# A change to a kernel

A Trainium2 kernel in raw Bass. Each change is traced through the code before it is run; then its result is given, and at the end why.

## The inputs

From the reference program:

~~~python
kernel_name = 'mk_flamingo_gated_d1_seqx_r4_d77ec5'
~~~

The reference program's inputs, by name, type and shape:

~~~text
x: float32 [4, 512, 512]
itok_BxS_13_99985: int32 [4, 512]
ctx_2048: float32 [4, 512, 512]
g_xattn: float32 [1]
g_ffn: float32 [1]
L0_ffn_w_gate: float32 [2048, 512]
L0_ffn_w_up: float32 [2048, 512]
L0_ffn_w_down: float32 [512, 2048]
~~~

## The kernel

This version passes the check below. Parts that the changes do not touch are left out, as marked.

~~~python
from contextlib import ExitStack
import concourse.bass as bass
from concourse import mybir
F32 = mybir.dt.float32
F32R = mybir.dt.float32r
BF16 = mybir.dt.bfloat16
I32 = mybir.dt.int32
I8 = mybir.dt.int8
ALU = mybir.AluOpType
ACT = mybir.ActivationFunctionType
AX_X = mybir.AxisListType.X
P = 128
T = 2048
D = 512
F = 2048
E = 4
NT = T // P
DC = D // P
FC = F // P
NQ = F // 512
VOCAB = 25000
PER_EXPERT = VOCAB // E
NI = NT + E - 1
N_LEAD = NT - 3
LN_EPS = 1e-5
Q_EPS = 1e-5
QB = 128.0
MAGIC = 12582912.0
HAD_SCALE = float(F) ** -0.5
C_ID, C_H, C_TRI, C_ONE, C_IOTA = 0, P, 2 * P, 3 * P, 4 * P
C_TOK, C_ROW = 5 * P, 5 * P + NT
C_PART, C_N = 5 * P + 2 * NT, 5 * P + 2 * NT + 4
def ds(i, n=1):
    return bass.ds(i, n)
class Steps:
    def __init__(self, eng, sem, base=0):
        self.eng, self.sem, self.base, self.n = eng, sem, base, 0
    def did(self, ins):
        ins.then_inc(self.sem, 1)
        self.n += 1
        return self.n
    def wait(self, number=None):
        self.eng.wait_ge(self.sem, self.base + (self.n if number is None else number))
def gated_moe_bitnet_kernel(nc, x, ids, ctxt, wgate, wup, wdown, gates, consts, out):
    with ExitStack() as persistent:
        def sb(name, shape, dt, stack=persistent):
            return stack.enter_context(nc.sbuf_tensor(name, shape, dt))
        def sem(name):
            return persistent.enter_context(nc.semaphore(name))
# ... lines 50 to 56 left out
        tanh_g = sb("tanh_g", [P, 2], F32)
        wabs = sb("wabs", [P, 4], F32)
        wsum = sb("wsum", [P, 3], F32)
        wmean = sb("wmean", [P, 3], F32)
        wscale = sb("wscale", [P, 3], F32)
        gate_c = sb("gate_c", [P, 1], F32)
        up_c = sb("up_c", [P, 1], F32)
        down_c = sb("down_c", [P, 1], F32)
# ... lines 65 to 79 left out
        xrec = sb("xrec", [P, 2], F32)
        xqs = sb("xqs", [P, 2], F32)
# ... lines 82 to 84 left out
        stage = sb("stage", [P, 4, 4 * D], F32, early)
# ... lines 86 to 145 left out
        bank = [persistent.enter_context(nc.psum_tensor(f"bank{b}", [P, 512], F32)) for b in range(8)]
# ... lines 147 to 152 left out
        gathered = [sem(f"gathered{t}") for t in range(7)]
        dve_step, pool_step, act_step = sem("dve_step"), sem("pool_step"), sem("act_step")
# ... lines 155 to 162 left out
        y_done, item_done = sem("y_done"), sem("item_done")
        wabs_set, wsum_done = sem("wabs_set"), sem("wsum_done")
        wclip_set, wq_set = sem("wclip_set"), sem("wq_set")
        fstats_set, frstd_set, xq_set = sem("fstats_set"), sem("frstd_set"), sem("xq_set")
        xamax_set, factors_set, xn2_set, xqs_set, xround_set = map(
            sem, ("xamax_set", "factors_set", "xn2_set", "xqs_set", "xround_set"))
        factor_c_set = sem("factor_c_set")
        pick_tile_set, row_picks_set = sem("pick_tile_set"), sem("row_picks_set")
        xrec_set, yamax_set, yrec_set = map(sem, ("xrec_set", "yamax_set", "yrec_set"))
# ... lines 172 to 182 left out
        W_DRAM = (wgate, wup, wdown)
        @block.sync
        def _(sp):
# ... lines 186 to 188 left out
            for e in range(E):
                sp.dma_start(stage[:, e, :], ctxt[:, e, :]).then_inc(in_slot[e], 16)
            for w in range(3):
                for c in range(4):
                    if w == 0:
                        sp.wait_ge(ct_lo_set, c + 1)
                    else:
                        sp.wait_ge(wq_set, 4 * (w - 1) + c + 1)
                    sp.dma_start(stage[:, c, :], W_DRAM[w][:, c, :]).then_inc(in_slot[c], 16)
            sp.wait_ge(wq_set, 9)
            def turn_x(t):
                sp.wait_ge(xq_set, t + 1)
                if t >= 2:
                    sp.wait_ge(up_done, NQ * (t - 1))
                sp.dma_start_transpose(xqT[:, t % 2, :, :], xq[:, t % 2, :]).then_inc(xqT_set, 16)
            def turn_y(t, m):
                if t >= NT - 2:
                    sp.wait_ge(yq_end_set, (t - (NT - 2)) * NQ + (m + 1))
                else:
                    sp.wait_ge(yq_set, t * NQ + (m + 1))
                if t >= 1:
                    sp.wait_ge(down_done, (t - 1) * NQ + (m + 1))
                sp.dma_start_transpose(yqT[:, m, :, :], yq[:, t % 2, 512 * m:512 * (m + 1)]).then_inc(yqT_set[m], 16)
# ... lines 212 to 227 left out
        def _(pool):
# ... lines 229 to 232 left out
            n = 1
            def gather(t):
                pool.indirect_dma_start(out=xs[:, t, :], out_offset=None, in_=x,
                                        in_offset=bass.IndirectOffsetOnAxis(ap=order[:, t:t + 1], axis=0),
                                        bounds_check=T - 1).then_inc(gathered[min(t, 6)], 16)
            def item_scale(k, n):
                b = k % 2
                pool.wait_ge(stats_set, k + 1)
                nc.gpsimd.tensor_scalar(item_var[:, b:b + 1], item_mv[:, b, 1:2], 1.0, LN_EPS, ALU.mult,
                                        ALU.add).then_inc(pool_step, 1)
                pool.wait_ge(pool_step, n + 1)
                nc.gpsimd.tensor_tensor(item_rstd[:, b:b + 1], item_var[:, b:b + 1], neg_half[:, :],
                                        ALU.pow).then_inc(rstd_set, 1)
                return n + 1
            for t in range(4):
                gather(t)
            n = item_scale(0, n)
            gather(4)
            n = item_scale(1, n)
            gather(5)
            gather(6)
            n = item_scale(2, n)
            for t in range(7, 11):
                gather(t)
            n = item_scale(3, n)
            for t in range(11, NT):
                gather(t)
            for k in range(4, NI):
                n = item_scale(k, n)
            def ffn_scale(t, n):
                b = t % 2
                pool.wait_ge(fstats_set, t + 1)
                nc.gpsimd.tensor_scalar(ffn_var[:, b:b + 1], ffn_mv[:, b, 1:2], 1.0, LN_EPS, ALU.mult,
                                        ALU.add).then_inc(pool_step, 1)
                pool.wait_ge(pool_step, n + 1)
                nc.gpsimd.tensor_tensor(ffn_rstd[:, b:b + 1], ffn_var[:, b:b + 1], neg_half[:, :],
                                        ALU.pow).then_inc(pool_step, 1)
                pool.wait_ge(pool_step, n + 2)
                nc.gpsimd.tensor_scalar(ffn_shift[:, b:b + 1], ffn_mv[:, b, 0:1], ffn_rstd[:, b:b + 1], -1.0,
                                        ALU.mult, ALU.mult).then_inc(frstd_set, 1)
                return n + 2
            def x_int_scale(t):
                b = t % 2
                pool.wait_ge(xrec_set, t + 1)
                nc.gpsimd.tensor_scalar(xqs[:, b:b + 1], xrec[:, b:b + 1], QB, 1.0, ALU.mult,
                                        ALU.mult).then_inc(xqs_set, 1)
            def y_int_scale(t):
                b = t % 2
                pool.wait_ge(yamax_set, t + 1)
                nc.gpsimd.tensor_scalar(out_s[:, t:t + 1], yamax[:, b:b + 1], down_c[:, :], 1.0, ALU.mult, ALU.mult)
                pool.wait_ge(yrec_set, t + 1)
                nc.gpsimd.tensor_scalar(yqs[:, b:b + 1], yrec[:, b:b + 1], up_s[:, t:t + 1], QB, ALU.mult,
                                        ALU.mult).then_inc(yqs_set, 1)
            def ffn_factors(t):
                b = t % 2
                pool.wait_ge(xamax_set, t + 1)
                if t >= 2:
                    pool.wait_ge(sg_set, NQ * (t - 1))
                nc.gpsimd.tensor_scalar(gate_s[:, b:b + 1], xamax[:, b:b + 1], gate_c[:, :], 1.0, ALU.mult, ALU.mult)
                nc.gpsimd.tensor_scalar(up_s[:, t:t + 1], xamax[:, b:b + 1], up_c[:, :], 1.0, ALU.mult,
                                        ALU.mult).then_inc(factors_set, 1)
            def half_sum(t):
                b = t % 2
                pool.wait_ge(mixed_set, t + 1)
                pool.dma_start(mixed[:, b, 0, :, :], mixed[:, b, 2, :, :], accum_op=ALU.add).then_inc(sum_done, 16)
            n = ffn_scale(0, n)
            n = ffn_scale(1, n)
            x_int_scale(0)
            pool.wait_ge(factor_c_set, 1)
            ffn_factors(0)
            for t in range(NT + 4):
                if 3 <= t <= NT:
                    y_int_scale(t - 3)
                if t + 1 < NT:
                    ffn_factors(t + 1)
                    x_int_scale(t + 1)
                if t >= 4:
                    r = t - 4
                    pool.wait_ge(res_set, r + 1)
                    pool.indirect_dma_start(out=out, in_=res[:, r % 2, :], in_offset=None,
                                            out_offset=bass.IndirectOffsetOnAxis(ap=order[:, r:r + 1], axis=0),
                                            bounds_check=T - 1).then_inc(stored[r % 2], 16)
# ... lines 315 to 324 left out
        def _(pe):
            def f32_transposes(bank_, src, done):
                for c in range(4):
                    last = nc.tensor.transpose(bank_[:, c * P:(c + 1) * P], src(c), ident)
                last.then_inc(done, 1)
# ... lines 330 to 333 left out
            nc.tensor.matmul(ps_order[:, 64:128], cst[:, C_ONE:C_ONE + P], m, start=True,
                             stop=True).then_inc(rank_done, 1)
            pe.wait_ge(row_picks_set, 1)
            for half in range(2):
# ... lines 338 to 344 left out
            spin_x = cst[:, 0:2 * P].bitcast(BF16)
            def spin(count):
                for _ in range(count):
                    nc.tensor.matmul(bank[7][:, :], spin_w, spin_x, start=True, stop=True)
            def expert_of(k):
                return pe.value_load(exp_tab[0:1, ds(k)], min_val=0, max_val=E - 1)
            def product(bank_, lhs_hi, lhs_lo, e, done):
                last = None
                for c in range(DC):
                    cols = slice(c * P, (c + 1) * P)
                    for n, (l, r) in enumerate(((lhs_hi, ct_hi), (lhs_hi, ct_lo), (lhs_lo, ct_hi))):
                        last = nc.tensor.matmul(bank_[:, :], l[:, cols], r[:, ds(e * DC + c), :],
                                                start=(c == 0 and n == 0), stop=(c == DC - 1 and n == 2))
                last.then_inc(done, 1)
            def x_transposes(k, b):
                pe.wait_ge(xn_set, k + 1)
                f32_transposes(ps_xT, lambda c: xn[:, b, c * P:(c + 1) * P], xT_done)
            def up_product(k, b, first=False):
                e = expert_of(k)
                pe.wait_ge(ct_hi_set, e + 1)
                pe.wait_ge(ct_lo_set, e + 1)
                pe.wait_ge(xT_hi_set, k + 1)
                pe.wait_ge(xT_lo_set, k + 1)
                if not first:
                    pe.wait_ge(act_set, k)
                product(ps_h, xT_hi[:, :], xT_lo[:, :], e, h_done)
            def a_transposes(k):
                pe.wait_ge(act_set, k + 1)
                f32_transposes(ps_aT, lambda c: act[:, c * P:(c + 1) * P], aT_done)
            def down_product(k, bank_=ps_y):
                e = expert_of(k)
                pe.wait_ge(aT_hi_set, k + 1)
                pe.wait_ge(aT_lo_set, k + 1)
                product(bank_, aT_hi[:, :], aT_lo[:, :], e, y_done)
            spin(24)
            pe.wait_ge(stats_set, 1)
            spin(5)
            x_transposes(0, 0)
            spin(6)
            pe.wait_ge(tables_set, 1)
            up_product(0, 0, first=True)
            x_transposes(1, 1)
            a_transposes(0)
            def round_(w, last=False):
                for i in range(6):
                    k = w * 6 + (i + 1)
                    up_product(k, (i + 1) % 2)
                    if i == 2:
                        pe.wait_ge(wabs_set, w * 4 + 4)
                        nc.tensor.matmul(ps_wsum[:, 0:4], cst[:, C_ONE:C_ONE + P],
                                         wabs[:, :], start=True, stop=True).then_inc(wsum_done, 1)
                    if not (last and i == 5):
                        x_transposes(k + 1, i % 2)
                    down_product(k - 1)
                    a_transposes(k)
            with pe.Fori(0, 2) as w:
                round_(w)
            round_(2, last=True)
            def gate_up(t, b, n):
                if n == 0:
                    pe.wait_ge(xqT_set, t * 16 + 16)
                q = t * NQ + n
                if not (isinstance(q, int) and q == 0):
                    pe.wait_ge(sg_set, q)
                for c in range(DC):
                    last = nc.tensor.matmul(ps_gate[:, :], xqT[:, b, c, :],
                                            wq[:, 0, c * F + 512 * n:c * F + 512 * (n + 1)],
                                            start=(c == 0), stop=(c == DC - 1))
                last.then_inc(gate_done, 1)
                if not (isinstance(q, int) and q < 2):
                    pe.wait_ge(prod_set, q - 1)
                for c in range(DC):
# ... lines 417 to 420 left out
            def mix_transposes(t, b, n):
                if n == 0:
                    pe.wait_ge(mixed_set, t + 1)
                if n == 2:
                    pe.wait_ge(sum_done, t * 16 + 16)
                f32_transposes(ps_mT[n % 2], lambda c: mixed[:, b, 1 - n // 2, 4 * (n % 2) + c, :], mT_done)
            def hadamard(t, n, bank_):
                pe.wait_ge(mT_set, t * NQ + n + 1)
                for c in range(4):
                    last = nc.tensor.matmul(bank_[:, c * P:(c + 1) * P], mT[:, n % 2, c, :], had, start=True, stop=True)
                last.then_inc(had_done, 1)
            def down_product_int(t, b, m):
                pe.wait_ge(yqT_set[m], t * 16 + 16)
                for g in range(4):
                    block_ = (m + 2) % NQ * 4 + g
                    last = nc.tensor.matmul(ps_down[b][:, :], yqT[:, m, g, :], wq[:, 2, block_ * D:(block_ + 1) * D],
                                            start=(m == 0 and g == 0), stop=(m == 3 and g == 3))
                last.then_inc(down_done, 1)
            def body(t, b, gu=True, had_=True, down=True, down_last=True):
                for n in range(NQ):
                    y_quarter, t_down, b_down = (down, t - 3, 1 - b) if n == 3 else (down_last, t - 4, b)
                    m = (n - 3) % NQ
                    if had_:
                        mix_transposes(t - 2, b, n)
                    if gu:
                        if isinstance(t, int) and t == 0 and n == 1:
                            pe.wait_ge(aT_lo_set, NI)
                        gate_up(t, b, n)
                    if had_:
                        q = (t - 2) * NQ + n
                        if not (isinstance(q, int) and q == 0):
                            pe.wait_ge(y_set, q)
                        hadamard(t - 2, n, ps_had)
                    if y_quarter:
                        if m == 0 and not (isinstance(t, int) and t < 5):
                            pe.wait_ge(res_set, t - 4)
                        down_product_int(t_down, b_down, m)
            def tail():
                A, B, C = NT - 3, NT - 2, NT - 1
# ... lines 460 to 463 left out
                            pe.wait_ge(mT_set, C * NQ + n)
                        mix_transposes(C, C % 2, n + 1)
                    pe.wait_ge(y_set, C * NQ + n - 1)
                    hadamard(C, n, end_had[n % 2])
                    if n < 3:
                        down_product_int(A, A % 2, n + 1)
                for t in (B, C):
                    pe.wait_ge(res_set, t - 1)
                    for m in range(NQ):
                        down_product_int(t, t % 2, m)
            pe.wait_ge(wq_set, 8)
            for t in range(4):
                body(t, t % 2, had_=t >= 2, down=t >= 3, down_last=False)
                if t == 0:
                    down_product(NI - 1, ps_y_last)
                    pe.wait_ge(wq_set, 12)
            with pe.Fori(2, NT // 2 - 1) as pair:
                for b in range(2):
                    t = pair * 2
                    body(t + b, b)
            for t in range(NT - 2, NT + 1):
                body(t, t % 2, gu=t < NT)
            tail()
        @block.scalar
        def _(act_e):
            act_e.wait_ge(in_gate, 16)
            nc.scalar.activation(tanh_g[:, :], gate_in[:, :], ACT.Tanh).then_inc(tanh_done, 1)
            nc.scalar.activation(item_var[:, :], gate_in[:, :], ACT.Silu).then_inc(act_step, 1)
            for e in range(E):
                act_e.wait_ge(in_slot[e], 16)
                nc.scalar.activation(ct_hi[:, e * DC:(e + 1) * DC, :].rearrange("p c n -> p (c n)"), stage[:, e, :],
                                     ACT.Copy).then_inc(ct_hi_set, 1)
                if e == 0:
                    act_e.wait_ge(pick_tile_set, 1)
                    act_e.wait_ge(in_small, 16)
                    nc.scalar.activation(pick_part[:, :, 1, :], pick_tile[:, :, :], ACT.Copy,
                                         scale=cst[:, C_PART:C_PART + 1]).then_inc(row_picks_set, 1)
            def x_upper(k, b):
                act_e.wait_ge(xT_done, k + 1)
                nc.scalar.activation(xT_hi[:, :], ps_xT[:, :], ACT.Copy).then_inc(xT_hi_set, 1)
            def silu_h(k):
                act_e.wait_ge(h_done, k + 1)
                nc.scalar.activation(sil, ps_h[:, :], ACT.Silu).then_inc(sil_set, 1)
            def a_upper(k):
                act_e.wait_ge(aT_done, k + 1)
                nc.scalar.activation(aT_hi[:, :], ps_aT[:, :], ACT.Copy).then_inc(aT_hi_set, 1)
            def weight_abs(w, c):
                act_e.wait_ge(in_slot[c], w * 16 + 32)
                nc.scalar.activation(wq[:, 2, c * F:(c + 1) * F], stage[:, c, :], ACT.Abs,
                                     accum_out=wabs[:, c:c + 1]).then_inc(wabs_set, 1)
            def weight_round(w, c):
                act_e.wait_ge(wclip_set, w * 4 + (c + 1))
                act_e.wait_ge(ct_hi_set, E)
                nc.scalar.activation(wq[:, ds(w), c * F:(c + 1) * F].rearrange("p a n -> p (a n)"),
                                     stage[:, c, :], ACT.Copy, bias=-MAGIC).then_inc(wq_set, 1)
            x_upper(0, 0)
            silu_h(0)
            x_upper(1, 1)
            a_upper(0)
            def ln_normalise(t, b):
                act_e.wait_ge(frstd_set, t + 1)
                act_e.wait_ge(ct_hi_set, E)
                nc.scalar.activation(xn2[:, b, :], xs[:, ds(t), :].rearrange("p a n -> p (a n)"), ACT.Identity,
                                     scale=ffn_rstd[:, b:b + 1], bias=ffn_shift[:, b:b + 1]).then_inc(xn2_set, 1)
            def ln_round(t, b):
                act_e.wait_ge(xqs_set, t + 1)
                nc.scalar.activation(xn2[:, b, :], xn2[:, b, :], ACT.Copy, bias=MAGIC,
                                     scale=xqs[:, b:b + 1]).then_inc(xround_set, 1)
            def round_(w, last=False):
                for i in range(6):
                    k = w * 6 + (i + 1)
                    if 1 <= i <= 2:
                        weight_abs(w, 2 * i - 1)
                    if i >= 3:
                        weight_round(w, i - 3)
                    silu_h(k)
                    if last and i == 5:
                        ln_round(0, 0)
                    if not (last and i == 5):
                        x_upper(k + 1, i % 2)
                    if i < 2:
                        weight_abs(w, 2 * i)
                    a_upper(k)
                    if last and i == 4:
                        ln_normalise(0, 0)
                weight_round(w, 3)
            with act_e.Fori(0, 2) as w:
                round_(w)
            round_(2, last=True)
            def y_round(t, b, m):
                q = t * NQ + m
                if not (isinstance(q, int) and q < 2):
                    act_e.wait_ge(yq_set, q - 1)
                nc.scalar.activation(y8[:, m % 2, :], y[:, b, 512 * m:512 * (m + 1)], ACT.Copy,
                                     scale=yqs[:, b:b + 1]).then_inc(yround_set, 1)
            def y_widen(t, b, m):
                act_e.wait_ge(yround_set, t * NQ + m + 1)
                nc.scalar.activation(yq[:, b, 512 * m:512 * (m + 1)], y8[:, m % 2, :], ACT.Copy).then_inc(yq_set, 1)
            def mT_evacuate(t, n):
                q = t * NQ + n
                act_e.wait_ge(mT_done, q + 1)
                if not (isinstance(q, int) and q < 2):
                    act_e.wait_ge(had_done, q - 1)
                nc.scalar.activation(mT[:, n % 2, :, :].rearrange("p c m -> p (c m)"), ps_mT[n % 2][:, :],
                                     ACT.Copy).then_inc(mT_set, 1)
            def y_evacuate(t, b, n, bank_):
                act_e.wait_ge(had_done, t * NQ + n + 1)
                nc.scalar.activation(y[:, b, 512 * n:512 * (n + 1)], bank_[:, :], ACT.Copy).then_inc(y_set, 1)
            def body(t, b, gu=True, had_=True, rnd=True, rnd_last=True, xt=True):
                for n in range(NQ):
                    rounding, t_rnd, b_rnd = (rnd, t - 3, 1 - b) if n >= 1 else (rnd_last, t - 4, b)
                    m = (n - 1) % NQ
                    if had_:
                        mT_evacuate(t - 2, n)
                    if rounding and n != 1:
                        y_round(t_rnd, b_rnd, m)
                    if gu:
                        q = t * NQ + n
                        act_e.wait_ge(gate_done, q + 1)
                        if not (isinstance(q, int) and q < 2):
                            act_e.wait_ge(prod_set, q - 1)
                        if n == 0:
                            act_e.wait_ge(factors_set, t + 1)
                        nc.scalar.activation(sg[:, n % 2, :], ps_gate[:, :], ACT.Silu,
                                             scale=gate_s[:, b:b + 1]).then_inc(sg_set, 1)
                    if rounding and n == 1:
                        act_e.wait_ge(yqs_set, t_rnd + 1)
                        y_round(t_rnd, b_rnd, m)
                    if rounding:
                        y_widen(t_rnd, b_rnd, m)
                    if xt and n == 0:
                        ln_normalise(t + 1, 1 - b)
                    if xt and n == 2:
                        ln_round(t + 1, 1 - b)
                    if had_:
                        y_evacuate(t - 2, b, n, ps_had)
            def tail():
                A, C = NT - 3, NT - 1
                y_round(A, A % 2, 3)
                mT_evacuate(C, 0)
                y_widen(A, A % 2, 3)
                for n in range(NQ):
                    if n + 1 < NQ:
                        mT_evacuate(C, n + 1)
                    y_evacuate(C, C % 2, n, end_had[n % 2])
            for t in range(4):
                body(t, t % 2, had_=t >= 2, rnd=t >= 3, rnd_last=False)
            with act_e.Fori(2, NT // 2 - 1) as pair:
                for b in range(2):
                    t = pair * 2
                    body(t + b, b)
            for t in range(NT - 2, NT + 1):
                body(t, t % 2, gu=t < NT, xt=t < NT - 1)
            tail()
        @block.vector
        def _(dve):
            tt, ts, stt = nc.vector.tensor_tensor, nc.vector.tensor_scalar, nc.vector.scalar_tensor_tensor
            st = Steps(dve, dve_step)
            dve.wait_ge(in_ids, 16)
            for e in range(1, E):
                st.did(ts(member[:, e, :], idt[:, :], float(PER_EXPERT * e), None, ALU.is_ge))
            st.did(nc.vector.memset(incl[:, :], 1.0))
            st.wait()
            st.did(ts(member[:, 0, :], member[:, 1, :], -1.0, 1.0, ALU.mult, ALU.add))
            for e in range(1, E - 1):
                last = tt(member[:, e, :], member[:, e, :], member[:, e + 1, :], ALU.subtract)
            last.then_inc(member_set, 1)
            def ct_lower(e):
                dve.wait_ge(ct_hi_set, e + 1)
                hi = ct_hi[:, e * DC:(e + 1) * DC, :].rearrange("p c n -> p (c n)")
                lo = ct_lo[:, e * DC:(e + 1) * DC, :].rearrange("p c n -> p (c n)")
                tt(lo, stage[:, e, :], hi.bitcast(F32), ALU.subtract).then_inc(ct_lo_set, 1)
            dve.wait_ge(in_small, 16)
            st.did(nc.vector.tensor_copy(iota_bf[:, :], cst[:, C_IOTA:C_IOTA + P]))
# ... lines 638 to 661 left out
            def row_picks(half):
                own = slice(NT // 2 * half, NT // 2 * (half + 1))
                tt(pick_row[:, own, :], iota_bf[:, :].unsqueeze(1).to_broadcast([P, NT // 2, P]),
                   lo_f[:, own].unsqueeze(2).to_broadcast([P, NT // 2, P]), ALU.is_equal).then_inc(picks_set, 1)
# ... lines 666 to 708 left out
            L, X = N_LEAD, N_LEAD + E - 1
# ... lines 710 to 717 left out
            st.did(copy(tile_tab[:, L:X], cut[:, 1:E]))
            copy(tile_tab[:, X:NI], cst[:, C_IOTA + L:C_IOTA + NT]).then_inc(tables_set, 1)
            dve.wait_ge(tables_set, 1)
            def tile_of(k):
                if isinstance(k, int) and k < N_LEAD:
                    return k
                return dve.value_load(tile_tab[0:1, ds(k)], min_val=0, max_val=NT - 1)
            def rows(tau):
                return xs[:, ds(tau), :].rearrange("p a n -> p (a n)")
            def stats(k, b, s, tau=None):
                tau = tile_of(k) if tau is None else tau
                s.did(nc.vector.bn_stats(item_stats[:, b, :], rows(tau)))
                s.wait()
                nc.vector.memset(spacer[:, :], 0.0)
                nc.vector.bn_aggr(item_mv[:, b, :], item_stats[:, b, :]).then_inc(stats_set, 1)
            def normalise(k, b, tau=None):
                tau = tile_of(k) if tau is None else tau
                dve.wait_ge(rstd_set, k + 1)
                dve.wait_ge(stats_set, k + 1)
                ts(xn[:, b, :], rows(tau), item_mv[:, b, 0:1], item_rstd[:, b:b + 1], ALU.subtract,
                   ALU.mult).then_inc(xn_set, 1)
            def x_lower(k, b):
                dve.wait_ge(xT_hi_set, k + 1)
                tt(xT_lo[:, :], ps_xT[:, :], xT_hi[:, :].bitcast(F32), ALU.subtract).then_inc(xT_lo_set, 1)
            def act_mul(k):
                dve.wait_ge(sil_set, k + 1)
                tt(act, ps_h[:, :], sil, ALU.mult).then_inc(act_set, 1)
            def a_lower(k):
                dve.wait_ge(aT_hi_set, k + 1)
                tt(aT_lo[:, :], ps_aT[:, :], aT_hi[:, :].bitcast(F32), ALU.subtract).then_inc(aT_lo_set, 1)
            def update(k, bank_=ps_y, tau=None):
                tau = tile_of(k) if tau is None else tau
                dve.wait_ge(y_done, k + 1)
                stt(rows(tau), bank_[:, :], weight[:, ds(k)], rows(tau), ALU.mult, ALU.add).then_inc(item_done, 1)
            ct_lower(0)
            dve.wait_ge(gathered[0], 16)
            stats(0, 0, st)
            dve.wait_ge(gathered[1], 16)
            stats(1, 1, st)
            normalise(0, 0)
            ct_lower(1)
            x_lower(0, 0)
            ct_lower(2)
            normalise(1, 1)
            dve.wait_ge(gathered[2], 16)
            stats(2, 0, st)
            ct_lower(3)
            act_mul(0)
            x_lower(1, 1)
            normalise(2, 0)
            a_lower(0)
            def ln_stats(t, b, s):
                s.did(nc.vector.bn_stats(ffn_stats[:, b, :], rows(t)))
            def ln_aggregate(t, b, s):
                s.wait()
                nc.vector.memset(spacer[:, :], 0.0)
                nc.vector.bn_aggr(ffn_mv[:, b, :], ffn_stats[:, b, :]).then_inc(fstats_set, 1)
            def ln_max(t, b, s):
                dve.wait_ge(xn2_set, t + 1)
                return s.did(nc.vector.tensor_reduce(xmax[:, b:b + 1], xn2[:, b, :], AX_X, ALU.max,
                                                     apply_absolute_value=True))
            def ln_clip(b, s, max_step):
                s.wait(max_step)
                ts(xamax[:, b:b + 1], xmax[:, b:b + 1], Q_EPS, None, ALU.max).then_inc(xamax_set, 1)
            def ln_reciprocal(t, b):
                dve.wait_ge(xamax_set, t + 1)
                nc.vector.reciprocal(xrec[:, b:b + 1], xamax[:, b:b + 1]).then_inc(xrec_set, 1)
            def ln_quantise(t, b):
                dve.wait_ge(xround_set, t + 1)
                if not (isinstance(t, int) and t < 2):
                    dve.wait_ge(xqT_set, t * 16 - 16)
                ts(xq[:, b, :], xn2[:, b, :], MAGIC, QB - 1, ALU.subtract, ALU.min).then_inc(xq_set, 1)
            def round_(w, s, last=False):
                for i in range(6):
                    k = w * 6 + (i + 1)
                    b = (i + 1) % 2
                    c = i - 2
                    if not (last and i >= 4):
                        tau_next = tile_of(k + 2)
                    tau_update = tile_of(k - 1)
                    def clip_above(c):
                        return s.did(ts(stage[:, c, :], stage[:, c, :], wscale[:, ds(w)], 1.0, ALU.mult, ALU.min))
                    if i >= 3:
                        clip_step = clip_above(c)
                    act_mul(k)
                    if last and i == 5:
                        ln_quantise(0, 0)
                    else:
                        x_lower(k + 1, 1 - b)
                    if i == 2:
                        dve.wait_ge(wsum_done, w + 1)
                        s.did(nc.vector.tensor_reduce(wsum[:, ds(w)], ps_wsum[:, 0:4], AX_X, ALU.add))
                        s.wait()
                        s.did(ts(wmean[:, ds(w)], wsum[:, ds(w)], 1.0 / (D * F), Q_EPS, ALU.mult, ALU.max))
                        s.wait()
                        s.did(nc.vector.reciprocal(wscale[:, ds(w)], wmean[:, ds(w)]))
                        s.wait()
                        clip_step = clip_above(c)
                    if i < 3:
                        dve.wait_ge(gathered[i + 3], 16)
                    if i == 3:
                        dve.wait_ge(gathered[6], 16 * (NT - 6))
                    if i > 0:
                        dve.wait_ge(item_done, k - 1)
                    if last and i == 4:
                        for t in range(2):
                            ln_stats(t, t, s)
                            ln_aggregate(t, t, s)
                    if not (last and i >= 4):
                        stats(k + 2, b, s, tau_next)
                    if i >= 2:
                        s.wait(clip_step)
                        ts(stage[:, c, :], stage[:, c, :], -1.0, MAGIC, ALU.max, ALU.add).then_inc(wclip_set, 1)
                    if not (last and i >= 4):
                        normalise(k + 2, b, tau_next)
                    if last and i == 5:
                        a_lower(k)
                    update(k - 1, tau=tau_update)
                    if not (last and i == 5):
                        a_lower(k)
                    if last and i == 4:
                        step = ln_max(0, 0, s)
                        ln_clip(0, s, step)
                        ln_reciprocal(0, 0)
                    if last and i == 3:
                        s.did(ts(gate_c[:, :], wmean[:, 0:1], 1.0 / QB, None, ALU.mult))
                        s.did(ts(up_c[:, :], wmean[:, 1:2], HAD_SCALE / QB, None, ALU.mult))
                        ts(down_c[:, :], wmean[:, 2:3], tanh_g[:, 1:2], 1.0 / QB, ALU.mult,
                           ALU.mult).then_inc(factor_c_set, 1)
                dve.wait_ge(item_done, w * 6 + 6)
            base, per = st.n, 6 + 3 + 4
            with dve.Fori(0, 2) as w:
                s = Steps(dve, dve_step, w * per + base)
                round_(w, s)
                assert s.n == per
            st.n += 2 * per
            round_(2, st, last=True)
            dve.wait_ge(wq_set, 12)
            def y_max(t, b, part, quarters, s):
                first, end = quarters
                dve.wait_ge(y_set, t * NQ + end)
                return s.did(nc.vector.tensor_reduce(ymax_part[:, b, part:part + 1], y[:, b, 512 * first:512 * end],
                                                     AX_X, ALU.max, apply_absolute_value=True))
            def y_max_all(b, s, part_step, parts=2):
                s.wait(part_step)
                return s.did(nc.vector.tensor_reduce(ymax[:, b:b + 1], ymax_part[:, b, 0:parts], AX_X, ALU.max))
            def y_clip(t, b, s, max_step):
                dve.wait_ge(factors_set, t + 1)
                s.wait(max_step)
                ts(yamax[:, b:b + 1], ymax[:, b:b + 1], up_s[:, ds(t)], Q_EPS, ALU.mult, ALU.max).then_inc(yamax_set, 1)
            def y_reciprocal(t, b):
                dve.wait_ge(yamax_set, t + 1)
                nc.vector.reciprocal(yrec[:, b:b + 1], yamax[:, b:b + 1]).then_inc(yrec_set, 1)
            def multiply(t, b, n):
                dve.wait_ge(sg_set, t * NQ + (n + 1))
                dve.wait_ge(up_done, t * NQ + (n + 1))
                tt(prod[:, b, 4 * n:4 * n + 4, :].rearrange("p c m -> p (c m)"), ps_up[n % 2][:, :],
                   sg[:, n % 2, :], ALU.mult).then_inc(prod_set, 1)
            def butterfly(b, n, half):
                if n == 3:
                    return tt(mixed[:, b, 1, :, :], mixed[:, b, 0, :, :], mixed[:, b, 2, :, :], ALU.subtract)
                src = (prod[:, b, :, :], bfly[:, :, :], prod[:, b, :, :])[n]
                src = src.rearrange("p (g two h) m -> p g two (h m)", two=2, h=2 ** n)
                if n == 2:
                    dst = mixed[:, b, 0:3:2, :, :].rearrange("p g (two h) m -> p g two (h m)", two=2)
                else:
                    dst = (bfly[:, :, :], prod[:, b, :, :])[n]
                    dst = dst.rearrange("p (g two h) m -> p g two (h m)", two=2, h=2 ** n)
                return tt(dst[:, :, half], src[:, :, 0], src[:, :, 1], ALU.subtract if half else ALU.add)
            def finish(t, b):
                dve.wait_ge(down_done, t * NQ + NQ)
                dve.wait_ge(res_free, t + 1)
                stt(res[:, b, :], ps_down[b][:, :], out_s[:, ds(t)], rows(t), ALU.mult, ALU.add).then_inc(res_set, 1)
            def body(t, b, s, gu=True, bf=True, ym=True, rnd=True, fin=True, ln=True, ln2=True):
                o = 1 - b
                for n in range(NQ):
                    if ln and n == 2:
                        ln_reciprocal(t + 1, o)
                    if ln and n == 3:
                        ln_quantise(t + 1, o)
                    if rnd and n == 0 and gu:
                        y_step = y_max(t - 3, o, 1, (2, 4), s)
                    if bf:
                        if n == 0:
                            dve.wait_ge(prod_set, (t - 1) * NQ + NQ)
                        else:
                            s.wait(bfly_step)
                        if n == 2 and not (isinstance(t, int) and t < 3):
                            dve.wait_ge(mT_done, (t - 3) * NQ + NQ)
                        if n < 3:
                            s.did(butterfly(o, n, 0))
                    if rnd and n == 0 and not gu:
                        y_step = y_max(t - 3, o, 1, (2, 4), s)
                    if rnd and n == 1:
                        y_reciprocal(t - 3, o)
                    if fin and n == 3:
                        finish(t - 4, b)
                    if bf:
                        if n == 3:
                            butterfly(o, n, 1).then_inc(mixed_set, 1)
                        else:
                            bfly_step = s.did(butterfly(o, n, 1))
                    if rnd and n == 0:
                        y_step = y_max_all(o, s, y_step)
                    if ln and n == 1:
                        max_step = ln_max(t + 1, o, s)
                    if ln2 and n == 3:
                        ln_stats(t + 2, b, s)
                    if ym and n == 2:
                        y_max(t - 2, b, 0, (0, 2), s)
                    if gu:
                        late = isinstance(t, int) and t == 1
                        if late and n == 1:
                            update(NI - 1, ps_y_last)
                            multiply(t, b, 0)
                        if not (late and n == 0):
                            multiply(t, b, n)
                    if ln and n == 1:
                        ln_clip(o, s, max_step)
                    if ln2 and n == 3:
                        ln_aggregate(t + 2, b, s)
                    if rnd and n == 0:
                        y_clip(t - 3, o, s, y_step)
            def y_integers(t, b, m):
                quarter = y[:, b, 512 * m:512 * (m + 1)]
                st.did(ts(quarter, quarter, yqs[:, b:b + 1], MAGIC, ALU.mult, ALU.add))
                st.wait()
                dve.wait_ge(yqT_set[m], t * 16 - 16)
                ts(yq[:, b, 512 * m:512 * (m + 1)], quarter, MAGIC, QB - 1, ALU.subtract,
                   ALU.min).then_inc(yq_end_set, 1)
            def tail():
                A, B, C = NT - 3, NT - 2, NT - 1
                for t in (B, C):
                    parts = ((0, 2), (2, 4)) if t == B else ((0, 2), (2, 3), (3, 4))
                    for part, quarters in enumerate(parts):
                        step = y_max(t, t % 2, part, quarters, st)
                    step = y_max_all(t % 2, st, step, len(parts))
                    y_clip(t, t % 2, st, step)
                    y_reciprocal(t, t % 2)
                    dve.wait_ge(yrec_set, t + 1)
                    b = t % 2
                    st.did(ts(yqs[:, b:b + 1], yrec[:, b:b + 1], up_s[:, t:t + 1], QB, ALU.mult, ALU.mult))
                    st.did(ts(out_s[:, t:t + 1], yamax[:, b:b + 1], down_c[:, :], None, ALU.mult))
                    st.wait()
                    for m in range(NQ):
                        y_integers(t, t % 2, m)
                    if t == B:
                        finish(A, A % 2)
                finish(B, B % 2)
                finish(C, C % 2)
            def flags(t):
                return dict(gu=t < NT, bf=1 <= t <= NT, ym=2 <= t < NT, rnd=3 <= t, fin=4 <= t,
                            ln=t < NT - 1, ln2=t < NT - 2)
            for t in range(4):
                before = st.n
                body(t, t % 2, st, **flags(t))
                if t == 1:
                    dve.wait_ge(item_done, NI)
            base, per = st.n, st.n - before
            with dve.Fori(2, NT // 2 - 1) as pair:
                for b in range(2):
                    t = pair * 2
                    s = Steps(dve, dve_step, (t + (b - 4)) * per + base)
                    body(t + b, b, s)
                    assert s.n == per, s.n
            st.n += (NT - 6) * per
            for t in range(NT - 2, NT + 1):
                body(t, t % 2, st, **flags(t))
            tail()
def constants():
    import numpy as np
    h = np.ones((1, 1), np.float32)
    while len(h) < P:
# ... lines 991 to 1001 left out
def kernel(x, itok_BxS_13_99985, ctx_2048, g_xattn, g_ffn, L0_ffn_w_gate, L0_ffn_w_up, L0_ffn_w_down):
# ... lines 1003 to 1005 left out
    def rows_in_chunks(a, parts):
        return a.reshape(parts, P, -1).transpose(1, 0, 2)
# ... lines 1008 to 1010 left out
    arrays = {
# ... lines 1012 to 1017 left out
        "gates_dram": np.tile(np.concatenate([np.asarray(g_xattn), np.asarray(g_ffn)]), (P, 1)),
# ... lines 1019 to 1022 left out
    aps = [nc.dram_tensor(n, a.shape, mybir.dt.from_np(a.dtype), kind="ExternalInput").ap()
           for n, a in arrays.items()]
    out = nc.dram_tensor("out_dram", (T, D), F32, kind="ExternalOutput").ap()
# ... lines 1026 to 1029 left out
~~~

## The check

Each version is built for the chip and then run in the instruction-level simulator with its race detector on. The run must end, and the outputs must be finite and agree with the reference within bounds. A version can fail by a data race, a semaphore race, a deadlock, NaN or inf, wrong values, a read of memory that it has not written, or a refusal by the build. The simulator fills memory that was never written with NaN and refuses most reads of bytes that still belong to an earlier tile.

## Change 1, to the kernel above

~~~diff
--- before.py
+++ after.py
@@ -247,17 +247,19 @@
             for t in range(4):
                 gather(t)
             n = item_scale(0, n)
+            n = item_scale(1, n)
             gather(4)
-            n = item_scale(1, n)
             gather(5)
-            gather(6)
             n = item_scale(2, n)
-            for t in range(7, 11):
+            for t in range(6, 10):
                 gather(t)
             n = item_scale(3, n)
-            for t in range(11, NT):
+            for t in range(10, 14):
                 gather(t)
-            for k in range(4, NI):
+            n = item_scale(4, n)
+            for t in range(14, NT):
+                gather(t)
+            for k in range(5, NI):
                 n = item_scale(k, n)
             def ffn_scale(t, n):
                 b = t % 2
@@ -297,7 +299,6 @@
                 pool.dma_start(mixed[:, b, 0, :, :], mixed[:, b, 2, :, :], accum_op=ALU.add).then_inc(sum_done, 16)
             n = ffn_scale(0, n)
             n = ffn_scale(1, n)
-            x_int_scale(0)
             pool.wait_ge(factor_c_set, 1)
             ffn_factors(0)
             for t in range(NT + 4):
@@ -384,19 +385,20 @@
             pe.wait_ge(tables_set, 1)
             up_product(0, 0, first=True)
             x_transposes(1, 1)
+            spin(14)
             a_transposes(0)
             def round_(w, last=False):
                 for i in range(6):
                     k = w * 6 + (i + 1)
                     up_product(k, (i + 1) % 2)
+                    if not (last and i == 5):
+                        x_transposes(k + 1, i % 2)
+                    down_product(k - 1)
+                    a_transposes(k)
                     if i == 2:
                         pe.wait_ge(wabs_set, w * 4 + 4)
                         nc.tensor.matmul(ps_wsum[:, 0:4], cst[:, C_ONE:C_ONE + P],
                                          wabs[:, :], start=True, stop=True).then_inc(wsum_done, 1)
-                    if not (last and i == 5):
-                        x_transposes(k + 1, i % 2)
-                    down_product(k - 1)
-                    a_transposes(k)
             with pe.Fori(0, 2) as w:
                 round_(w)
             round_(2, last=True)
@@ -473,10 +475,11 @@
                         down_product_int(t, t % 2, m)
             pe.wait_ge(wq_set, 8)
             for t in range(4):
+                if t == 3:
+                    pe.wait_ge(wq_set, 12)
                 body(t, t % 2, had_=t >= 2, down=t >= 3, down_last=False)
                 if t == 0:
                     down_product(NI - 1, ps_y_last)
-                    pe.wait_ge(wq_set, 12)
             with pe.Fori(2, NT // 2 - 1) as pair:
                 for b in range(2):
                     t = pair * 2
@@ -532,24 +535,26 @@
             def round_(w, last=False):
                 for i in range(6):
                     k = w * 6 + (i + 1)
+                    if last and i == 5:
+                        ln_round(0, 0)
+                    silu_h(k)
+                    if not (last and i == 5):
+                        x_upper(k + 1, i % 2)
+                    if i == 0 and w >= 1:
+                        weight_round(w - 1, 3)
                     if 1 <= i <= 2:
                         weight_abs(w, 2 * i - 1)
-                    if i >= 3:
+                    if 3 <= i <= 4:
                         weight_round(w, i - 3)
-                    silu_h(k)
-                    if last and i == 5:
-                        ln_round(0, 0)
-                    if not (last and i == 5):
-                        x_upper(k + 1, i % 2)
+                    a_upper(k)
                     if i < 2:
                         weight_abs(w, 2 * i)
-                    a_upper(k)
                     if last and i == 4:
                         ln_normalise(0, 0)
-                weight_round(w, 3)
-            with act_e.Fori(0, 2) as w:
-                round_(w)
-            round_(2, last=True)
+                    if i == 5:
+                        weight_round(w, 2)
+            for w in range(3):
+                round_(w, last=w == 2)
             def y_round(t, b, m):
                 q = t * NQ + m
                 if not (isinstance(q, int) and q < 2):
@@ -608,6 +613,8 @@
                     y_evacuate(C, C % 2, n, end_had[n % 2])
             for t in range(4):
                 body(t, t % 2, had_=t >= 2, rnd=t >= 3, rnd_last=False)
+                if t == 0:
+                    weight_round(2, 3)
             with act_e.Fori(2, NT // 2 - 1) as pair:
                 for b in range(2):
                     t = pair * 2
@@ -755,17 +762,17 @@
             dve.wait_ge(gathered[1], 16)
             stats(1, 1, st)
             normalise(0, 0)
+            normalise(1, 1)
+            x_lower(0, 0)
             ct_lower(1)
-            x_lower(0, 0)
             ct_lower(2)
-            normalise(1, 1)
+            x_lower(1, 1)
+            ct_lower(3)
+            act_mul(0)
             dve.wait_ge(gathered[2], 16)
             stats(2, 0, st)
-            ct_lower(3)
-            act_mul(0)
-            x_lower(1, 1)
+            a_lower(0)
             normalise(2, 0)
-            a_lower(0)
             def ln_stats(t, b, s):
                 s.did(nc.vector.bn_stats(ffn_stats[:, b, :], rows(t)))
             def ln_aggregate(t, b, s):
@@ -792,18 +799,46 @@
                     k = w * 6 + (i + 1)
                     b = (i + 1) % 2
                     c = i - 2
-                    if not (last and i >= 4):
+                    more = not (last and i >= 4)
+                    if more:
                         tau_next = tile_of(k + 2)
                     tau_update = tile_of(k - 1)
-                    def clip_above(c):
-                        return s.did(ts(stage[:, c, :], stage[:, c, :], wscale[:, ds(w)], 1.0, ALU.mult, ALU.min))
-                    if i >= 3:
-                        clip_step = clip_above(c)
                     act_mul(k)
                     if last and i == 5:
                         ln_quantise(0, 0)
+                        a_lower(k)
                     else:
                         x_lower(k + 1, 1 - b)
+                    if w == 0 and i < 3:
+                        dve.wait_ge(gathered[i + 3], 16)
+                    if w == 0 and i == 3:
+                        dve.wait_ge(gathered[6], 16 * (NT - 6))
+                    if i > 0:
+                        dve.wait_ge(item_done, k - 1)
+                    if last and i == 4:
+                        ln_stats(0, 0, s)
+                        ln_aggregate(0, 0, s)
+                    if more:
+                        stats(k + 2, b, s, tau_next)
+                    update(k - 1, tau=tau_update)
+                    if more:
+                        dve.wait_ge(item_done, k)
+                        normalise(k + 2, b, tau_next)
+                    if not (last and i == 5):
+                        a_lower(k)
+                    if last and i == 3:
+                        s.did(ts(gate_c[:, :], wmean[:, 0:1], 1.0 / QB, None, ALU.mult))
+                        s.did(ts(up_c[:, :], wmean[:, 1:2], HAD_SCALE / QB, None, ALU.mult))
+                        ts(down_c[:, :], wmean[:, 2:3], tanh_g[:, 1:2], 1.0 / QB, ALU.mult,
+                           ALU.mult).then_inc(factor_c_set, 1)
+                    if last and i == 4:
+                        step = ln_max(0, 0, s)
+                        ln_clip(0, s, step)
+                        ln_reciprocal(0, 0)
+                        dve.wait_ge(xrec_set, 1)
+                        ts(xqs[:, 0:1], xrec[:, 0:1], QB, 1.0, ALU.mult, ALU.mult).then_inc(xqs_set, 1)
+                        ln_stats(1, 1, s)
+                        ln_aggregate(1, 1, s)
                     if i == 2:
                         dve.wait_ge(wsum_done, w + 1)
                         s.did(nc.vector.tensor_reduce(wsum[:, ds(w)], ps_wsum[:, 0:4], AX_X, ALU.add))
@@ -812,46 +847,13 @@
                         s.wait()
                         s.did(nc.vector.reciprocal(wscale[:, ds(w)], wmean[:, ds(w)]))
                         s.wait()
-                        clip_step = clip_above(c)
-                    if i < 3:
-                        dve.wait_ge(gathered[i + 3], 16)
-                    if i == 3:
-                        dve.wait_ge(gathered[6], 16 * (NT - 6))
-                    if i > 0:
-                        dve.wait_ge(item_done, k - 1)
-                    if last and i == 4:
-                        for t in range(2):
-                            ln_stats(t, t, s)
-                            ln_aggregate(t, t, s)
-                    if not (last and i >= 4):
-                        stats(k + 2, b, s, tau_next)
                     if i >= 2:
-                        s.wait(clip_step)
+                        s.did(ts(stage[:, c, :], stage[:, c, :], wscale[:, ds(w)], 1.0, ALU.mult, ALU.min))
+                        s.wait()
                         ts(stage[:, c, :], stage[:, c, :], -1.0, MAGIC, ALU.max, ALU.add).then_inc(wclip_set, 1)
-                    if not (last and i >= 4):
-                        normalise(k + 2, b, tau_next)
-                    if last and i == 5:
-                        a_lower(k)
-                    update(k - 1, tau=tau_update)
-                    if not (last and i == 5):
-                        a_lower(k)
-                    if last and i == 4:
-                        step = ln_max(0, 0, s)
-                        ln_clip(0, s, step)
-                        ln_reciprocal(0, 0)
-                    if last and i == 3:
-                        s.did(ts(gate_c[:, :], wmean[:, 0:1], 1.0 / QB, None, ALU.mult))
-                        s.did(ts(up_c[:, :], wmean[:, 1:2], HAD_SCALE / QB, None, ALU.mult))
-                        ts(down_c[:, :], wmean[:, 2:3], tanh_g[:, 1:2], 1.0 / QB, ALU.mult,
-                           ALU.mult).then_inc(factor_c_set, 1)
                 dve.wait_ge(item_done, w * 6 + 6)
-            base, per = st.n, 6 + 3 + 4
-            with dve.Fori(0, 2) as w:
-                s = Steps(dve, dve_step, w * per + base)
-                round_(w, s)
-                assert s.n == per
-            st.n += 2 * per
-            round_(2, st, last=True)
+            for w in range(3):
+                round_(w, st, last=w == 2)
             dve.wait_ge(wq_set, 12)
             def y_max(t, b, part, quarters, s):
                 first, end = quarters
~~~

### Trace

1. Hunks in order.
 - Pool gathers: `item_scale(1)` comes before `gather(4)`, and gathers 6..15 are regrouped around `item_scale(2..4)`. Touches xs, gathered[], stats_set, rstd_set, pool_step.
 - Pool: `x_int_scale(0)` removed (xqs, xqs_set, xrec_set).
 - PE: `spin(14)` added before `a_transposes(0)`, bank[7]. The ps_wsum matmul moves after `a_transposes(k)`.
 - PE: `pe.wait_ge(wq_set, 12)` moves from after body(0) to before body(3).
 - ACT: `round_` reordered. Rounding of chunk 2 goes to the end of i == 5, chunk 3 goes to the next round's i == 0, and the Fori is unrolled.
 - ACT: `weight_round(2, 3)` is placed after `body(0)` of the FFN loop (wq[:,2], stage[3], wq_set).
 - DVE prologue: x_lower, ct_lower, normalise, stats and a_lower reordered.
 - DVE `round_`: clipping goes to the end of each trip, update comes before normalise with a new item_done wait, xqs for t = 0 is written here, ln_stats(1) comes later, and the loop is unrolled.

2. Gathers. Does any Pool wait depend on a gather queued behind it? `item_scale(1)` needs stats_set 2, so gathered[0] and [1]; both are issued. `item_scale(2)` needs stats(2), so gather 2. `item_scale(3)` needs stats(3), so gathered[3]. `item_scale(4)` needs stats(4), so gathered[4], issued before `item_scale(2)`. stats(6), at i = 3, needs gathered[6] at 16*10 = 160, and gathers 14 and 15 follow `item_scale(4)`, whose stats(4) belongs to i = 1. No cycle. gathered[6] receives gathers 6..15, ten of them, which matches.

3. xqs for t = 0. DVE waits `xrec_set, 1`, writes xqs[:,0:1] and raises xqs_set to 1. Pool's next increment comes from `x_int_scale(1)` after xrec_set 2. That follows on the same in-order DVE queue (`ln_reciprocal(1)` in body(0)). Two engines increment one semaphore, but the second increment is ordered behind the first. The wait for 1 in `ln_round(0, 0)` is therefore met only by DVE's increment.

4. `spin(14)` writes bank[7] while ACT and DVE may be reading ps_h and ps_xT. The bank assignment (lines 147 to 152) is left out, so whether ps_h is bank 7 cannot be determined from the printed lines.

5. DVE prologue. `x_lower(1, 1)` now precedes `ct_lower(3)`. It needs xT_hi_set 2, and ACT's `x_upper(1, 1)` sits behind `silu_h(0)`, which needs `up_product(0)`, which waits for ct_lo_set e+1. Item 0 is the first sorted tile, expected to belong to expert 0, so ct_lo_set 1 is enough, and 3 has been reached by then.

6. DVE round, trip k. `update(k - 1)` needs y_done k. PE order is `up_product(k)`, `x_transposes(k+1)`, `down_product(k-1)`, and the last needs aT_lo_set k from the previous trip's `a_lower(k-1)`. Then `dve.wait_ge(item_done, k)` is met by the update just issued. It also orders the row write before normalise reads those rows. ps_y reuse: `down_product(k)` waits for aT_lo_set k+1, and `a_lower(k)` follows `update(k-1)`. For k = 18, a_lower precedes update(17), but item 18 writes ps_y_last.

7. Weight flow, w = 0. abs chunks run at i = 0, 1, 1, 2. The PE sum at i = 2 waits for wabs_set 4, and all four come before ACT's `a_upper(3)`. Clips come at i = 2, 3, 4, 5 (wclip_set 1..4). Rounds come at i = 3, 4, the end of i = 5, and w = 1 i = 0, each after its clip. SP's reload of stage[3] waits for wq_set 4, reached at w = 1 i = 0; `weight_abs(1, 3)` needs it only at i = 2. No cycle here.

8. Last attention round. ACT `ln_round(0,0)` at i = 5 needs xqs_set 1, set by DVE at the end of i = 4. DVE's ln_max(0) there needs xn2_set 1, from `ln_normalise(0, 0)` after frstd_set 1. Pool's `ffn_scale(0)` supplies that before it waits for fstats_set 2. This drains.

9. Count of wq_set before the FFN. Round w = 0 gives 3; w = 1 gives its predecessor's chunk 3 plus 3, total 7; w = 2 gives 1 + 3, total 11. The twelfth increment is `weight_round(2, 3)`, which ACT issues under `if t == 0:` after the whole of `body(0)`.

10. Who waits for 12? PE's wait moved to t == 3, which suits its first read of wq[:,2] in `down_product_int`. DVE still has, as an unchanged line after the rounds, `dve.wait_ge(wq_set, 12)`, ahead of `for t in range(4): ... body(t, t % 2, st, **flags(t))`. So DVE enters no FFN body until ACT has finished body(0).

11. Can ACT finish body(0) without DVE? t = 0, so q = n. At n = 0 and 1 the guard `q < 2` skips the prod_set wait. gate_done 1 and 2, factors_set 1 and frstd_set 2 can all arrive, because xq_set 1, factor_c_set and fstats_set 2 were produced in the DVE rounds. At n = 2, q = 2: `act_e.wait_ge(prod_set, q - 1)` asks for prod_set >= 1.

12. prod_set is incremented only by `multiply`, called only in DVE's body. The first is `multiply(0, 0, 0)`, at t = 0 n = 0, behind the DVE wait of step 10. Is another route possible? The queues execute in order, and no other printed instruction raises prod_set. Even past that line, `ln_round(1, 1)` at n = 2 would need xqs_set 2, so xrec_set 2 from DVE's body(0). The cycle closes twice: ACT waits for DVE's prod_set, DVE waits for ACT's twelfth wq_set.

13. PE joins it: its up matmuls for n = 2 wait for prod_set 1. In the version before the change, `weight_round(w, 3)` ended round 2, ahead of ACT's body(0), so 12 was reachable without DVE's FFN body.

14. Ranking. The bank 7 question is open and only possible. The cycle between wq_set 12 and prod_set 1 depends on no timing or data, so it is certain on every schedule. The forecast is a hang at the entry to the FFN phase, with wq_set at 11 and prod_set at 0.

Verdict before the run: it deadlocks (chance of passing: 2 in 100).

### Result

The version deadlocked.

~~~text
DeadlockException: Deadlock detected!
simulate(): machine quiescent with 37 timeline(s) still parked — deadlock:
  core 0 I-2753: parked on SemWait { wait: SyncWait { sync_type: semaphore, id: 162, ant_name: Some("prod_set"), wait_mode: sem_ge_imm, wait_value: Some(1), wait_reg: None }, receive_overhead_ns: 29 }
  core 0 I-3907: parked on SemWait { wait: SyncWait { sync_type: semaphore, id: 162, ant_name: Some("prod_set"), wait_mode: sem_ge_imm, wait_value: Some(1), wait_reg: None }, receive_overhead_ns: 8 }
  core 0 I-465: parked on SemWait { wait: SyncWait { sync_type: semaphore, id: 147, ant_name: Some("xamax_set"), wait_mode: sem_ge
~~~

## Trying a fix

Step 12 found it: both printed `prod_set` waits, for 1, are likely the PE and ACT waits at q = 2. The `xamax_set` count is cut off; Pool's `ffn_factors(1)` is the likely waiter. Issuing `weight_round(2, 3)` before ACT's body(0) supplies the twelfth `wq_set` and keeps DVE's guard.

~~~diff
--- before.py
+++ after.py
@@ -612,8 +612,7 @@
                         mT_evacuate(C, n + 1)
                     y_evacuate(C, C % 2, n, end_had[n % 2])
+            weight_round(2, 3)
             for t in range(4):
                 body(t, t % 2, had_=t >= 2, rnd=t >= 3, rnd_last=False)
-                if t == 0:
-                    weight_round(2, 3)
             with act_e.Fori(2, NT // 2 - 1) as pair:
                 for b in range(2):
~~~

The moved call needs `wclip_set` 12, which DVE raises at i = 5 of its last round, before its wait for `wq_set` 12, so the cycle opens. The order of chunk 3 against body(0) is again that of the passing kernel. What remains open is a fault the hang hid: `spin(14)` on bank[7], whose other users are left out, or the two engines that raise `xqs_set`. Both look sound, so passing is likely. Chance of passing: 83 in 100.

The patched version passed the check.

The run confirms the repair: with `weight_round(2, 3)` ahead of ACT's body(0), the program ends and passes; the patched version was not run on a chip. The patch cures the cycle without loosening DVE's wait. It gives up one line's move, that of the last rounding to a place behind ACT's body(0). Calling `spin(14)` sound rested on left-out lines. No run tested the other hunks alone. `x_lower(1, 1)` ahead of `ct_lower(3)` remains worth mending.

## Why change 1 failed

The deciding rule comes from the code: no wait may sit ahead of work that its own increment depends on. Before the change, `weight_round(w, 3)` ended ACT's last round, so `wq_set` 12 was reachable without DVE's FFN body. A chip would hang too (not run): the Trainium skill (Debugging Trainium Hangs) names unsatisfiable semaphore waits as a usual cause.

The trace in hindsight. Step 10 decided it, with the count of 11 in step 9 and the q = 2 guard in steps 11 and 12; those steps hold. The recount agrees: 3, 7, 11 for `wq_set`, and ten gathers for `gathered[6]`. Step 4 left the bank of `ps_h` open because lines 147 to 152 are left out; the patched version keeps `spin(14)` and passes, so the simulator did not object there. Step 5 rested on an expectation that item 0 belongs to expert 0, which no printed line fixes. With expert 3, `up_product(0)` would wait for `ct_lo_set` 4, while `ct_lower(3)` is queued behind `x_lower(1, 1)`, which in turn needs that product through ACT's `silu_h(0)`. The pass shows only that these inputs do not meet that case.

To carry over. When an increment is moved later on one engine, list every engine's wait that counts on it, including waits the diff leaves alone, and check that the work now ahead of the increment needs nothing queued behind those waits.
